# A change to a kernel

A Trainium2 kernel in raw Bass. Each change is traced through the code before it is run; then its result is given, and at the end why.

## The reference

~~~python
import numpy as np
import jax
import jax.numpy as jnp
def _softmax(x, axis=-1):
    return jax.nn.softmax(x, axis=axis)
def _gelu(x):
    return jax.nn.gelu(x, approximate=True)
def _silu(x):
    return jax.nn.silu(x)
def _sigmoid(x):
    return jax.nn.sigmoid(x)
def _layernorm(x, axis=-1, eps=1e-05):
    m = jnp.mean(x, axis=axis, keepdims=True)
    v = jnp.var(x, axis=axis, keepdims=True)
    return (x - m) / jnp.sqrt(v + eps)
def _scatter_add(tgt, idx, src, axis=0):
    return tgt.at[idx].add(src)
def _segment_sum(src, seg, n):
    return jax.ops.segment_sum(src, seg, n)
kernel_name = 'mk_gnn_ffn_d1_gnn_r8_130099'
def setup_inputs(seed: int=0):
    np.random.seed(seed)
    _w = jnp.asarray
    def _rec_inputs():
        import jax
        import jax.numpy as jnp
        _gk = jax.random.key(seed)
        x = -0.0006008 + 1.001 * jax.random.normal(jax.random.fold_in(_gk, 1), (6250, 256), jnp.float32)
        _s = jax.random.randint(jax.random.fold_in(_gk, 2), (50000,), 0, 6250, jnp.int32)
        _d = jax.random.randint(jax.random.fold_in(_gk, 3), (50000,), 0, 6250, jnp.int32)
        _loop = jnp.arange(6250, dtype=jnp.int32)
        src = jnp.concatenate([_s, _d, _loop])
        dst = jnp.concatenate([_d, _s, _loop])
        _o = jnp.argsort(dst, stable=True)
        src = src[_o]
        dst = dst[_o]
        return (x, src, dst)
    x, src, dst = _rec_inputs()
    def _L0_gnn_setup():
        import jax, jax.numpy as jnp
        import numpy as np
        N_NODES = 1250
        N_EDGES = 20000
        D = 256
        P = 2.0
        key = jax.random.key(seed)
        k1, k2, k3, k4 = jax.random.split(key, 4)
        X = jax.random.normal(k1, (N_NODES, D), dtype=jnp.float32)
        edge_index = jax.random.randint(k2, (2, N_EDGES), 0, N_NODES, dtype=jnp.int64)
        scale = 1.0 / np.sqrt(D)
        W_root = jax.random.normal(k3, (D, D), dtype=jnp.float32) * scale
        W_neigh = jax.random.normal(k4, (D, D), dtype=jnp.float32) * scale
        b = jnp.zeros((D,), dtype=jnp.float32)
        return {'X': X, 'edge_index': edge_index, 'W_root': W_root, 'W_neigh': W_neigh, 'b': b}
    _L0_gnn_all = _L0_gnn_setup()
    _L0_gnn_in = {k: v for k, v in _L0_gnn_all.items() if k in ('W_root', 'W_neigh', 'b')}
    del _L0_gnn_all
    def _L0_ffn_setup():
        import jax, jax.numpy as jnp
        import numpy as np
        E, D, H, TOP_K = (6, 256, 256, 2)
        ROUTER_H = D // 2
        key = jax.random.key(seed)
        ks = jax.random.split(key, 12)
        s = 1.0 / np.sqrt(D)
        sh = 1.0 / np.sqrt(H)
        sr = 1.0 / np.sqrt(ROUTER_H)
        return {'features': jax.random.normal(ks[0], (8, 512, D), dtype=jnp.float32), 'router_w1': jax.random.uniform(ks[1], (D, ROUTER_H), jnp.float32, -s, s), 'router_b1': jnp.zeros((ROUTER_H,), jnp.float32), 'router_w2': jax.random.uniform(ks[2], (ROUTER_H, E), jnp.float32, -sr, sr), 'router_b2': jnp.zeros((E,), jnp.float32), 'expert_w1': jax.random.uniform(ks[3], (E, D, H), jnp.float32, -s, s), 'expert_b1': jnp.zeros((E, H), jnp.float32), 'expert_w2': jax.random.uniform(ks[4], (E, H, H), jnp.float32, -sh, sh), 'expert_b2': jnp.zeros((E, H), jnp.float32), 'expert_w3': jax.random.uniform(ks[5], (E, H, D), jnp.float32, -sh, sh), 'expert_b3': jnp.zeros((E, D), jnp.float32)}
    _L0_ffn_all = _L0_ffn_setup()
    _L0_ffn_in = {k: v for k, v in _L0_ffn_all.items() if k in ('router_w1', 'router_b1', 'router_w2', 'router_b2', 'expert_w1', 'expert_b1', 'expert_w2', 'expert_b2', 'expert_w3', 'expert_b3')}
    del _L0_ffn_all
    return {'x': x, 'src': src, 'dst': dst, 'L0_gnn_W_root': _L0_gnn_in['W_root'], 'L0_gnn_W_neigh': _L0_gnn_in['W_neigh'], 'L0_gnn_b': _L0_gnn_in['b'], 'L0_ffn_router_w1': _L0_ffn_in['router_w1'], 'L0_ffn_router_b1': _L0_ffn_in['router_b1'], 'L0_ffn_router_w2': _L0_ffn_in['router_w2'], 'L0_ffn_router_b2': _L0_ffn_in['router_b2'], 'L0_ffn_expert_w1': _L0_ffn_in['expert_w1'], 'L0_ffn_expert_b1': _L0_ffn_in['expert_b1'], 'L0_ffn_expert_w2': _L0_ffn_in['expert_w2'], 'L0_ffn_expert_b2': _L0_ffn_in['expert_b2'], 'L0_ffn_expert_w3': _L0_ffn_in['expert_w3'], 'L0_ffn_expert_b3': _L0_ffn_in['expert_b3']}
def reference(x, src, dst, L0_gnn_W_root, L0_gnn_W_neigh, L0_gnn_b, L0_ffn_router_w1, L0_ffn_router_b1, L0_ffn_router_w2, L0_ffn_router_b2, L0_ffn_expert_w1, L0_ffn_expert_b1, L0_ffn_expert_w2, L0_ffn_expert_b2, L0_ffn_expert_w3, L0_ffn_expert_b3):
    import jax
    import jax.numpy as jnp
    def _L0_gnn_ref(X, edge_index, W_root, W_neigh, b):
        import jax, jax.numpy as jnp
        import numpy as np
        N_NODES = 1250
        N_EDGES = 20000
        D = 256
        P = 2.0
        n = X.shape[0]
        row, col = (edge_index[0], edge_index[1])
        ones = jnp.ones((row.shape[0],), dtype=X.dtype)
        deg = jax.ops.segment_sum(ones, row, num_segments=n)
        denom = jnp.maximum(deg, 1.0)[:, None]
        neigh_sum = jax.ops.segment_sum(X[col], row, num_segments=n)
        neigh_mean = neigh_sum / denom
        H = jax.nn.relu(X @ W_root + neigh_mean @ W_neigh + b)
        diffs = jnp.abs(H[row] - H[col]) ** P
        gg = jax.ops.segment_sum(diffs, row, num_segments=n) / denom
        return jnp.tanh(gg)
    def _L0_ffn_ref(features, router_w1, router_b1, router_w2, router_b2, expert_w1, expert_b1, expert_w2, expert_b2, expert_w3, expert_b3):
        import jax, jax.numpy as jnp
        import numpy as np
        E, D, H, TOP_K = (6, 256, 256, 2)
        ROUTER_H = D // 2
        rh = jax.nn.relu(features @ router_w1 + router_b1)
        expert_logits = jax.nn.softmax(rh @ router_w2 + router_b2, axis=-1)
        top_w, top_i = jax.lax.top_k(expert_logits, TOP_K)
        routing_weights = jax.nn.softmax(top_w, axis=-1)
        h1 = jax.nn.relu(jnp.einsum('bsd,edh->bseh', features, expert_w1) + expert_b1)
        h2 = jax.nn.relu(jnp.einsum('bseh,ehf->bsef', h1, expert_w2) + expert_b2)
        expert_out = jnp.einsum('bsef,efo->bseo', h2, expert_w3) + expert_b3
        sel = jnp.take_along_axis(expert_out, top_i[:, :, :, None], axis=2)
        combined = jnp.sum(sel * routing_weights[..., None], axis=2)
        return combined
    edge_index = jnp.stack([src, dst])
    x = x + _L0_gnn_ref(_layernorm(x, axis=-1), edge_index, L0_gnn_W_root, L0_gnn_W_neigh, L0_gnn_b)
    x = x + _L0_ffn_ref(_layernorm(x, axis=-1)[None], L0_ffn_router_w1, L0_ffn_router_b1, L0_ffn_router_w2, L0_ffn_router_b2, L0_ffn_expert_w1, L0_ffn_expert_b1, L0_ffn_expert_w2, L0_ffn_expert_b2, L0_ffn_expert_w3, L0_ffn_expert_b3)[0]
    return x
_drawn_inputs = setup_inputs
def setup_inputs(seed=0):
    import zlib
    import numpy as np
    out = dict(_drawn_inputs(seed))
    spreads = {'L0_gnn_b': (0.0, 0.1),
     'L0_ffn_router_b1': (0.0, 0.1),
     'L0_ffn_router_b2': (0.0, 0.1),
     'L0_ffn_expert_b1': (0.0, 0.767),
     'L0_ffn_expert_b2': (0.0, 0.325),
     'L0_ffn_expert_b3': (0.0, 0.1)}
    factors = {}
    for name, (base, spread) in spreads.items():
        noise = np.random.default_rng([zlib.crc32(name.encode()), seed]).standard_normal(out[name].shape)
        drawn = base * np.exp(spread * noise) if base else spread * noise
        out[name] = jnp.asarray(drawn.astype(out[name].dtype))
    for name, factor in factors.items():
        out[name] = (out[name] * factor).astype(out[name].dtype)
    return out
~~~

## The kernel

This version passes the check below. Parts that the changes do not touch are left out, as marked.

~~~python
from contextlib import ExitStack
import concourse.bass as bass
from concourse import mybir
F32 = mybir.dt.float32
F16 = mybir.dt.float16
I32 = mybir.dt.int32
U32 = mybir.dt.uint32
ALU = mybir.AluOpType
ACT = mybir.ActivationFunctionType
AX_X = mybir.AxisListType.X
P = 128
EPS = 1e-5
SQUARES = 6
HOTS = 6
BANKS = 4
LAG = 3
TOP_PAD = 8
GROUP = 4
# ... lines 19 to 24 left out
class Queue:
    def __init__(self, lane):
        self.steps, self.lane, self.seen = [], lane, {}
    def put(self, issue, after=(), lane=None, by=1):
        waits = []
        for other, value in after:
            if self.seen.get(id(other), 0) < value:
                self.seen[id(other)] = value
                waits.append((other.sem, value))
        lane = lane or self.lane
        self.steps.append((waits, issue, lane.sem, by))
        return lane.add(by)
    def dma(self, lane, out, in_, after=()):
        return self.put(lambda e: e.dma_start(out, in_), after, lane, 16)
    def prepare(self, issue, after=()):
        self.steps.append(([(other.sem, value) for other, value in after], issue, None, 0))
    def wait(self, event):
        self.steps.append(([(event[0].sem, event[1])], None, None, 0))
# ... lines 43 to 50 left out
def gnn_moe_kernel(nc, x, src, dst, w_root, w_neigh, b_gnn, rw1, rb1, rw2, rb2,
                   ew1, eb1, ew2, eb2, ew3, eb3, out):
    N, D = x.shape
    E = src.shape[0]
    NE, _, HID = ew1.shape
    RH = rw1.shape[1]
    KD = D // P
    KH = HID // P
    NB = -(-N // P)
# ... lines 60 to 69 left out
    NT = ((E + C * NB * (R8 - 1)) // R8 + NB * (RT - 1)) // RT
# ... lines 71 to 77 left out
    with ExitStack() as ctx:
# ... lines 79 to 83 left out
        h_table = nc.dram_tensor("h_table", [NB * P, D], F32, kind="Internal").ap()
# ... lines 85 to 101 left out
        free = node[:, :, :].rearrange("p b d -> p (b d)")
# ... lines 103 to 117 left out
        upto, count, nrow, cum, row0, base, before, move = (take_cb() for _ in range(8))
# ... lines 119 to 124 left out
        ident = sb("ident", [P, P])
        below = sb("below", [P, P])
        ones = sb("ones", [P, P])
# ... lines 128 to 138 left out
        stats = sb("stats", [P, NB, 6])
        mv = sb("mv", [P, NB, 2])
        rstd = sb("rstd", [P, NB])
# ... lines 142 to 148 left out
        ps = [ctx.enter_context(nc.psum_tensor(f"ps{i}", [P, 512], F32)) for i in range(8)]
# ... lines 150 to 218 left out
        v_shift, v_picks, v_term, t_place = {}, {}, {}, {}
# ... lines 220 to 283 left out
        at = 0
# ... lines 285 to 360 left out
        def layer_norm_steps(stat_events, b0=0, n=NB):
            var, root, quot = (nsc[:, i, b0:b0 + n] for i in range(3))
            v0 = dve.put(lambda e: e.tensor_scalar(var, mv[:, b0:b0 + n, 1], EPS, None, ALU.add), after=stat_events)
            a0 = act.put(lambda e: e.activation(root, var, ACT.Sqrt), after=[v0])
            yield a0
            v1 = dve.put(lambda e: e.reciprocal(quot, root), after=[a0])
            v1 = dve.put(lambda e: e.tensor_tensor(quot, quot, var, ALU.mult), after=[v1])
            v1 = dve.put(lambda e: e.tensor_tensor(root, root, quot, ALU.add), after=[v1])
            v1 = dve.put(lambda e: e.tensor_scalar(root, root, 0.5, None, ALU.mult), after=[v1])
            yield dve.put(lambda e: e.reciprocal(rstd[:, b0:b0 + n], root), after=[v1])
        stat = [dve.put(lambda e, b=b: e.bn_stats(stats[:, b, :], node[:, b, :]), after=[got_x]) for b in range(NB)]
        v = [dve.put(lambda e, b=b: e.bn_aggr(mv[:, b, :], stats[:, b, :]), after=[stat[b]]) for b in range(NB)]
        _, v_rstd = layer_norm_steps(v)
        l_tab = lane("l_tab")
        CH = 7
        xn_at = {}
        def root_product(b):
            for j in range(KD):
                pe.put(lambda e, b=b, j=j: e.matmul(ps[6 + b % 2][:, 0:D], lhs[:, b % 2, j * P:(j + 1) * P],
                                                    wg[:, j, :], start=(j == 0), stop=False),
                       after=[moved[b], got_wg] + ([r_at[b - 2]] if b >= 2 else []))
            prod[b] = pe.put(lambda e, b=b: e.matmul(ps[6 + b % 2][:, 0:D], ones[0:1, :], bg[:, :],
                                                     start=False, stop=True))
            r_at[b] = act.put(lambda e, b=b: e.activation(node[:, b, :], ps[6 + b % 2][:, 0:D], ACT.Copy),
                              after=[prod[b], xn_written])
        for b in range(NB):
            xn_at[b] = v_xn = dve.put(lambda e, b=b: e.tensor_scalar(node[:, b, :], node[:, b, :], mv[:, b, 0:1], rstd[:, b:b + 1],
                                                          ALU.subtract, ALU.mult), after=[v_rstd])
            if b % CH == CH - 1 or b == NB - 1:
                b0 = b - b % CH
                xn_written = sp.dma(l_tab, xn_table[b0 * P:(b + 1) * P, :].rearrange("(b p) d -> p b d", p=P),
                                    node[:, b0:b + 1, :], after=[v_xn])
        turned, moved, prod, r_at = {}, {}, {}, {}
        def root_block(b):
            if b < NB:
                for j in range(KD):
                    turned[b] = pe.put(lambda e, j=j: e.transpose(ps[4 + b % 2][:, j * P:(j + 1) * P],
                                                                  node[:, b, j * P:(j + 1) * P], ident[:, :]),
                                       after=[xn_at[b], c_id] + ([moved[b - 2]] if b >= 2 else []))
                moved[b] = act.put(lambda e: e.activation(lhs[:, b % 2, 0:D], ps[4 + b % 2][:, 0:D], ACT.Copy),
# ... lines 401 to 404 left out
        whole, rest = divmod(NT, P)
# ... lines 406 to 408 left out
        if rest:
            listed = sp.dma(l_list, loaded_tiles[0:rest, whole, :], tiles_of[whole * P:NT, :])
        per = 512 // P
        for j in range(TJ):
            n = min(P, NT - j * P)
            t_list = pe.put(lambda e, j=j, n=n: e.transpose(
                ps[j // per][:, (j % per) * P:(j % per) * P + n], loaded_tiles[0:n, j, :], ident[0:n, 0:n]),
# ... lines 416 to 426 left out
        def edge_pass(table, table_written, width, first, square, beside=None):
            ready = dve.put(lambda e: e.memset(acc, 0.0), after=first + [scattered])
# ... lines 429 to 436 left out
            def add(k):
                def issue(e):
                    block = acc[:, bass.ds(place_of[k], width)]
                    return e.tensor_tensor(block, ps[k % BANKS][:, 0:width], block, ALU.add)
                added[k] = dve.put(issue, after=[summed[k], added.get(k - 1, ready)])
            for k in range(NT + LAG):
                if LAG <= k:
                    load_offset(k - LAG)
                if k < NT:
                    def free(depth):
# ... lines 447 to 449 left out
                    got[k] = pool.put(lambda e, k=k, row=row: e.indirect_dma_start(
                        out=row, out_offset=None, in_=table,
                        in_offset=bass.IndirectOffsetOnAxis(ap=idx[:, k:k + 1], axis=0)),
                        after=[v_idx, table_written] + free(ring), lane=l_row[slot], by=16)
                    hot_at[k] = dve.put(lambda e, k=k: e.tensor_scalar(
                        hot[:, k % HOTS, :], iota[:, :], local[:, k:k + 1], None, ALU.is_equal),
                        after=[v_local, c_iota] + free(HOTS))
                    need = [got[k], hot_at[k]]
                    moving, total = rows1[:, slot, :], ps[k % BANKS][:, 0:width]
                    if square:
                        squared[k] = act.put(lambda e, row=row, sq=sq: e.activation(rows2[:, sq, :], row, ACT.Square),
                                             after=[got[k]] + free(SQUARES))
                        need.append(squared[k])
                        moving = rows2[:, slot:sq + 1:sq - slot, :]
                        total = total.rearrange("p (a w) -> p a w", a=2)
                    need += [added[k - BANKS]] if k >= BANKS else list(first)
                    summed[k] = pe.put(lambda e, k=k, moving=moving, total=total: e.matmul(
                        total, hot[:, k % HOTS, :], moving, start=True, stop=True), after=need)
# ... lines 468 to 478 left out
        turned, moved, prod, h_at, v_mean, h_written = {}, {}, {}, {}, {}, None
# ... lines 480 to 483 left out
        def neighbour_product(b):
            nonlocal h_written
            for j in range(KD):
                prod[b] = pe.put(lambda e, b=b, j=j: e.matmul(
                    ps[HD + b % HD][:, 0:D], left[:, b % HD, j * P:(j + 1) * P], wg[:, KD + j, :],
                    start=(j == 0), stop=(j == KD - 1)), after=[moved[b]] + ([h_at[b - HD]] if b >= HD else []))
# ... lines 490 to 492 left out
            h_at[b] = act.put(lambda e, b=b: e.activation(node[:, b, :], pre[:, b % HD, :], ACT.Relu),
                              after=[v_pre])
            if b % CH == CH - 1 or b == NB - 1:
                b0 = b - b % CH
                h_written = sp.dma(l_tab, h_table[b0 * P:(b + 1) * P, :].rearrange("(b p) d -> p b d", p=P),
                                   node[:, b0:b + 1, :], after=[h_at[b], xn_written])
        for b in range(NB + 1):
            if b < NB:
                v_mean[b] = dve.put(lambda e, b=b: e.tensor_scalar(
                    mean[:, b % HD, :], by_block[:, b, 0:D], rden[:, b:b + 1], None, ALU.mult),
                    after=[v_rden] + ([turned[b - HD]] if b >= HD else []))
                for j in range(KD):
                    turned[b] = pe.put(lambda e, b=b, j=j: e.transpose(
                        ps[b % HD][:, j * P:(j + 1) * P], mean[:, b % HD, j * P:(j + 1) * P], ident[:, :]),
                        after=[v_mean[b]] + ([moved[b - HD]] if b >= HD else [sums1]))
                moved[b] = act.put(lambda e, b=b: e.activation(left[:, b % HD, :], ps[b % HD][:, 0:D], ACT.Copy),
# ... lines 509 to 511 left out
        sums2 = edge_pass(h_table, h_written, W2, [h_at[NB - 1], prod[NB - 1]], True)
        groups = [range(g, min(g + GROUP, NB)) for g in range(0, NB, GROUP)]
        cut = [0, 5, 10, len(groups)]
        chunks = [range(groups[i][0], groups[j - 1][-1] + 1) for i, j in zip(cut, cut[1:])]
        tiles_in = [(2 * P * len(c) + NE * (P - 1)) // P for c in chunks]
        tile0 = [sum(tiles_in[:s]) for s in range(len(chunks) + 1)]
        XT = tile0[-1]
        CB, CT = max(len(c) for c in chunks), max(tiles_in)
        assert CT <= P
        W12 = KD * HID + KH * HID + 2 * KH
        REC = W12 + KH * D + D
        at = 0
# ... lines 524 to 537 left out
        r1 = carve(KD, RH)
        r2 = carve(NE)
        NBR = 2 * NE * KH + 1
        bias_rows = carve(P)[0:NBR, :]
        row_b2 = carve(NE)[0:1, :]
        bias_cols = carve(NBR)
        br1 = bias_cols[:, 2 * NE * KH:NBR]
        xn = [carve(GROUP, D) for _ in range(2)]
        xnT = [carve(GROUP, KD, P) for _ in range(2)]
        rh = carve(GROUP * P)
        logits = carve(NB, TOP_PAD)
        gate = carve(2, NB)
        y_row = carve(2, NB, dt=U32)
        shift = carve(NB)
        lane_no = carve(1)
        routed = -(-at // W2)
        tok = carve(XT, dt=U32)
        rec_at = carve(XT, dt=I32)
        top, top_i, pick = (carve(CB, TOP_PAD) for _ in range(3))
        scal = carve(6, CB)
        chosen = carve(2, CB)
        picked = carve(2, NE * CB)
        member, total, cumul, place = (carve(NE * CB) for _ in range(4))
        spot, lane_f, tile_f = (carve(2, CB) for _ in range(3))
        spot_i, part_i = (carve(2 * CB, dt=I32) for _ in range(2))
        ex = carve(8, NE)
        ex_i = carve(NE, dt=I32)
        tile_hot = carve(CB * CT).bitcast(F16)
        past = carve(CT, NE - 1)
        sorting = -(-at // W2)
        row_b3 = carve(NE * D)[0:1, :]
        records = carve(NE, REC)
        records_flat = records.rearrange("p a b -> p (a b)")
        loaded = -(-at // W2)
        xT = carve(2, KD * P)
        h1, h2 = carve(KH * P), carve(KH * P)
        YB, YG, XR = 3, 6, 4
        y_out = carve(YB, D)
        y_in = carve(YG, D)
        assert at <= NB * W2
        wbuf = arena[:, 0:2 * W12].rearrange("p (r w) -> p r w", r=2)
        xg = arena[:, 2 * W12:2 * W12 + XR * D].rearrange("p (r d) -> p r d", r=XR)
        lane_hot = arena[:, 4 * 4 * D:4 * 4 * D + CB * P // 2].bitcast(F16).rearrange("p (b m) -> p b m", b=CB)
        assert 4 * 4 * D + CB * P <= SLOTS * W1 + 2 * D and 2 * W12 + XR * D <= 4 * 4 * D
        xn_at, xn_out, turned2, moved2, rh_at, log_ps, log_at, xnT_read = ({} for _ in range(8))
        sorted_at, gate_at, ready = {}, {}, {}
# ... lines 584 to 586 left out
        def load_router():
            clear = [x1_at[routed]]
            sp.dma(l_rw, r1, rw1.rearrange("(k p) n -> p k n", p=P), after=clear)
            sp.dma(l_rw, r2, rw2)
            sp.dma(l_rw, bias_rows[0:NE * KH, :], eb1.rearrange("e (k p) -> (e k) p", p=P))
# ... lines 592 to 600 stand in the diff
        def load_experts():
            clear = [x1_at[loaded]]
            for ex_ in range(NE):
                for at_, a in ((0, ew1), (KD * HID, ew2), (W12, ew3)):
                    sp.dma(l_ew, records[:, ex_, at_:at_ + KH * D].rearrange("p (k n) -> p k n", k=KH),
                           a[ex_].rearrange("(k p) n -> p k n", p=P), after=clear)
            ready["ew"] = sp.dma(l_ew, row_b3, eb3.rearrange("(a e) n -> a (e n)", a=1))
        def spread_biases():
            b3_at = {}
            clear = [x1_at[loaded]]
            for i in range(2):
                a = act.put(lambda e, i=i: e.activation(
                    records[:, :, W12 - 2 * KH + i * KH:W12 - KH + i * KH],
# ... lines 614 to 675 stand in the diff
            b0, n = blocks[0], len(blocks)
            lg = logits[:, b0:b0 + n, :]
            shape = [P, n, TOP_PAD]
            top_u = top_i.bitcast(U32)
            pk = pick[:, 0:n, :]
            s_sum, s_p1, s_p2, s_w1, s_w2, s_d = (scal[:, i, 0:n] for i in range(6))
            v = log_at[blocks[-1] // GROUP]
            was = [sorted_at[s - 1]] if s else [x1_at[sorting]]
            for i in range(n):
                v_t = dve.put(lambda e, i=i: e.max(top[:, i, :], lg[:, i, :]), after=[v] + was)
            yield
            for i in range(n):
                v_t = dve.put(lambda e, i=i: e.max_index(top_u[:, i, :], top[:, i, :], lg[:, i, :]), after=[v_t])
            yield
# ... lines 690 to 694 left out
            yield
            v = dve.put(lambda e: e.tensor_reduce(s_sum, pk[:, :, 0:NE], AX_X, ALU.add), after=[a])
            v = dve.put(lambda e: e.reciprocal(s_p1, s_sum), after=[v])
            v = dve.put(lambda e: e.tensor_tensor(s_p2, s_p2, s_p1, ALU.mult), after=[a2, v])
# ... lines 699 to 702 left out
            by_expert = [P, NE, n]
            is_ = [picked[:, c, 0:NE * n].rearrange("p (a b) -> p a b", a=NE) for c in range(2)]
            mem, tot, cum, plc = (t[:, 0:NE * n].rearrange("p (a b) -> p a b", a=NE)
                                  for t in (member, total, cumul, place))
            for c in range(2):
                v_is = dve.put(lambda e, c=c: e.tensor_tensor(
# ... lines 709 to 724 stand in the diff
            yield
            v = dve.put(lambda e: e.memset(prev[:, 0:1], 0.0), after=[v])
            v = dve.put(lambda e: e.tensor_copy(prev[:, 1:NE], cum[:, 0:NE - 1, n - 1]), after=[v])
            v = dve.put(lambda e: e.tensor_tensor(own, cum[:, :, n - 1], prev, ALU.subtract), after=[v])
            v = dve.put(lambda e: e.tensor_scalar(ex_i, own, float(P - 1), None, ALU.add), after=[v])
            v = dve.put(lambda e: e.tensor_scalar(ex_i, ex_i, 7, None, ALU.logical_shift_right), after=[v])
            v = dve.put(lambda e: e.tensor_copy(tiles, ex_i), after=[v])
            v = dve.put(lambda e: e.tensor_tensor_scan(upto_t, tiles, tiles, 0.0, ALU.add, ALU.bypass), after=[v])
            v = dve.put(lambda e: e.tensor_tensor(first_t, upto_t, tiles, ALU.subtract), after=[v])
            v = dve.put(lambda e: e.scalar_tensor_tensor(off, first_t, float(P), prev, ALU.mult, ALU.subtract),
                        after=[v])
            yield
# ... lines 737 to 743 stand in the diff
            for c in range(2):
                v = dve.put(lambda e, c=c: e.tensor_reduce(spot[:, c, 0:n], is_[c].rearrange("p a b -> p b a"),
                                                           AX_X, ALU.add), after=[v_p])
            spots = spot_i.rearrange("p (c b) -> p c b", c=2)[:, :, 0:n]
            parts = part_i.rearrange("p (c b) -> p c b", c=2)[:, :, 0:n]
            v = dve.put(lambda e: e.tensor_copy(y_row[:, :, b0:b0 + n], spot[:, :, 0:n]), after=[v])
            yield
# ... lines 751 to 753 left out
            v = dve.put(lambda e: e.tensor_scalar(parts, spots, 7, None, ALU.logical_shift_right), after=[v])
            v = dve.put(lambda e: e.tensor_copy(tile_f[:, :, 0:n], parts), after=[v])
            v = dve.put(lambda e: e.tensor_tensor(
                past[:, 0:nt, :], iota[:, 0:nt].unsqueeze(2).to_broadcast([P, nt, NE - 1]),
                upto_t[:, 0:NE - 1].unsqueeze(1).to_broadcast([P, nt, NE - 1]), ALU.is_ge), after=[v])
# ... lines 759 to 765 stand in the diff
            for c in range(2):
                yield
                v = dve.put(lambda e, c=c: e.tensor_tensor(
                    th[:, 1, :, :], iota[:, 0:nt].unsqueeze(1).to_broadcast(wide),
                    tile_f[:, c, 0:n].unsqueeze(2).to_broadcast(wide), ALU.is_equal), after=[v] + hot_read)
                dve.put(lambda e: e.tensor_scalar(th[:, 0, :, :], th[:, 1, :, :], lane_no, None, ALU.mult),
                        after=[v, ready["token"]])
                v = dve.put(lambda e: e.tensor_tensor(
                    th[:, 1, :, :], th[:, 1, :, :], iota[:, b0:b0 + n].unsqueeze(2).to_broadcast(wide), ALU.mult),
                    after=[dve.lane.add(0)])
                yield
                v = dve.put(lambda e, c=c: e.tensor_tensor(
                    lane_hot[:, 0:n, :], iota[:, :].unsqueeze(1).to_broadcast([P, n, P]),
# ... lines 779 to 791 stand in the diff
        l_xr = [lane("l_xr0"), lane("l_xr1")]
        xr = arena[:, 0:2 * XG * D].rearrange("p (h r d) -> p h r d", h=2, r=XG)
        XD = 8
        mid = arena[:, 2 * XG * D:2 * XG * D + XD * D].rearrange("p (r d) -> p r d", d=D)
        x1_at, tanh_at, prod_at, got_xr, stat = {}, {}, {}, {}, {}
        v_half = dve.put(lambda e: e.tensor_scalar(deg[:, :], deg[:, :], 0.5, None, ALU.mult), after=[sums2, v_rden])
        def reload_x(g):
            b, nb = g * XG, min(XG, NB - g * XG)
            full = min(nb, NB - 1 - b)
            free = [x1_at[b - XG - 1]] if g >= 2 else [sums2]
            if full:
                got_xr[g] = sp.dma(l_xr[g % 2], xr[:, g % 2, 0:full, :],
                                   x[b * P:(b + full) * P, :].rearrange("(b p) d -> p b d", p=P), after=free)
            if full < nb:
                zr = pool.put(lambda e: e.memset(xr[:, g % 2, full, :], 0.0), after=free)
                got_xr[g] = sp.dma(l_xr[g % 2], xr[0:LAST, g % 2, full, :], x[(NB - 1) * P:N, :], after=[zr])
        def half_products(b):
            t1 = mid[:, b % XD, :]
            v = dve.put(lambda e: e.scalar_tensor_tensor(t1, node[:, b, :], deg[:, b:b + 1], sq[:, b, 0:D],
                                                         ALU.mult, ALU.subtract),
                        after=[v_half, h_at[NB - 1]] + ([x1_at[b - XD]] if b >= XD else []))
            prod_at[b] = pool.put(lambda e: e.tensor_tensor(t1, t1, node[:, b, :], ALU.mult), after=[v])
        def finish_x1(b):
            t1 = mid[:, b % XD, :]
            v = dve.put(lambda e: e.scalar_tensor_tensor(t1, t1, 2.0, sq[:, b, D:W2], ALU.mult, ALU.add),
                        after=[prod_at[b]])
            tanh_at[b] = act.put(lambda e: e.activation(t1, t1, ACT.Tanh, scale=rden[:, b:b + 1]), after=[v])
        def add_x(b):
            g, i = divmod(b, XG)
            x1_at[b] = pool.put(lambda e: e.tensor_tensor(node[:, b, :], mid[:, b % XD, :], xr[:, g % 2, i, :],
                                                          ALU.add), after=[tanh_at[b], got_xr[g], prod_at[b]])
        def stats_x1(b):
            stat[b] = dve.put(lambda e: e.bn_stats(stats[:, b, :], node[:, b, :]), after=[x1_at[b]])
        routing, sorting_now, started, asked = [], [], 0, False
        def behind(done):
            nonlocal started, asked
            if done >= routed and not asked:
                load_router()
                asked = True
            if sorting_now and next(sorting_now[0], "end") == "end":
                sorting_now.pop(0)
            if done % 2 == 0 and done < NB - 1:
# ... lines 834 to 846 stand in the diff
        SKEW = 2
        for i in range(NB + 3 * SKEW):
            b = i - 2 * SKEW
            if 0 <= b < NB:
                add_x(b)
# ... lines 852 to 854 left out
                    load_experts()
            if i < NB:
                half_products(i)
            if 0 <= i - SKEW < NB:
                finish_x1(i - SKEW)
# ... lines 860 to 868 stand in the diff
        l_y = [lane(f"l_y{i}") for i in range(YB)]
        l_back = [lane(f"l_back{i}") for i in range(YG)]
        l_out = lane("l_out")
        got_x1, turned, moved, copied, t1_at, h1_at, t2_at, h2_at, t3_at, y_at, y_sent = ({} for _ in range(11))
        dve_rec, pe_rec = {}, {}
        chunk_of = [s for s, c in enumerate(tiles_in) for _ in range(c)]
        def record_of(k, engine, kept):
            def issue(e):
                kept[k] = nc.values_load(rec_at[0:1, k:k + 1], engines=[engine], min_val=0, max_val=(NE - 1) * REC,
                                         skip_runtime_bounds_check_because="a tile's expert is below NE")
            return issue
        def fetch(k):
            s = chunk_of[k]
            last = chunks[s][-1] // GROUP
            got_x1[k] = pool.put(lambda e: e.indirect_dma_start(
                out=xg[:, k % XR, :], out_offset=None, in_=xn_table,
                in_offset=bass.IndirectOffsetOnAxis(ap=tok[:, k:k + 1], axis=0)),
                after=[sorted_at[s], xn_out[last], xn_out[last - 1], done1] + ([turned[k - XR]] if k >= XR else []),
                lane=l_x[k % XR], by=16)
# ... lines 888 to 896 stand in the diff
            copied[k] = dve.put(lambda e: e.tensor_copy(wbuf[:, k % 2, :], records_flat[:, bass.ds(dve_rec[k], W12)]),
                                after=[ready["records"], done1] + ([h2_at[k - 2]] if k >= 2 else []))
        def layer(k, bank, left_at, moving, free, out_h, out_free, bias_at):
            for m in range(KH):
                for j in range(KD):
                    left = left_at + j * HID + m * P
                    t = pe.put(lambda e, m=m, j=j, left=left: e.matmul(
                        ps[bank][:, m * P:(m + 1) * P], wbuf[:, k % 2, left:left + P], moving[:, j * P:(j + 1) * P],
                        start=(j == 0), stop=(j == KD - 1)), after=free)
            for m in range(KH):
                a = act.put(lambda e, m=m: e.activation(
                    out_h[:, m * P:(m + 1) * P], ps[bank][:, m * P:(m + 1) * P], ACT.Relu,
                    bias=wbuf[:, k % 2, bias_at + m:bias_at + m + 1]), after=[t] + out_free)
# ... lines 910 to 931 stand in the diff
        back, added = {}, {}
        def bring_back(b):
            s = [b in c for c in chunks].index(True)
            for c in range(2):
                i = 2 * b + c
                back[i] = pool.put(lambda e, c=c, i=i: e.indirect_dma_start(
                    out=y_in[:, i % YG, :], out_offset=None, in_=y_table[s],
                    in_offset=bass.IndirectOffsetOnAxis(ap=y_row[:, c, b:b + 1], axis=0)),
                    after=[y_sent[tile0[s + 1] - 1 - j] for j in range(YB)] + [done1]
                    + ([added[i - YG]] if i >= YG else []), lane=l_back[i % YG], by=16)
        def add_back(b):
            nonlocal stored
            for c in range(2):
                i = 2 * b + c
                added[i] = dve.put(lambda e, c=c, i=i: e.scalar_tensor_tensor(
                    node[:, b, :], y_in[:, i % YG, :], gate[:, c, b:b + 1], node[:, b, :], ALU.mult, ALU.add),
                    after=[back[i]] + ([added[i - 1]] if c else []))
            g = b // GROUP
            if b == groups[g][-1]:
                b0 = groups[g][0]
                full = b + 1 if b < NB - 1 else b
                if full > b0:
                    stored = sp.dma(l_out, out[b0 * P:full * P, :].rearrange("(b p) d -> p b d", p=P),
                                    node[:, b0:full, :], after=[added[i]])
# ... lines 956 to 961 left out
        for k in range(2):
            turn(k)
            weights(k)
        layer1(0)
# ... lines 966 to 975 stand in the diff
            if k + 1 < XT:
                layer1(k + 1)
            if k:
                finish(k - 1)
# ... lines 980 to 985 stand in the diff
                before_ = chunks[s - 1]
                space = (tiles_in[s] - 4) / len(before_)
                for i, b in enumerate(before_):
                    at_ = 4 + int(i * space)
# ... lines 990 to 994 left out
        for i, b in enumerate(chunks[-1]):
# ... lines 996 to 999 left out
        for done in (stored, h_written, seg_out, list_zeroed, scattered, *xn_out.values(), *y_sent.values()):
            sp.wait(done)
# ... lines 1002 to 1020 left out
def kernel(**inputs):
# ... lines 1022 to 1026 left out
    for name in _INS:
        a = np.ascontiguousarray(inputs[name])
        arrays[f"in_{name}"] = a
        args.append(nc.dram_tensor(f"in_{name}", a.shape, mybir.dt.from_np(a.dtype), kind="ExternalInput").ap())
    args.append(nc.dram_tensor("result", arrays["in_x"].shape, F32, kind="ExternalOutput").ap())
    gnn_moe_kernel(nc, *args)
    done = run_bass_kernel_spmd(nc, [arrays], core_ids=[0])
    return done.results[0]["result"]
~~~

## The check

Each version is built for the chip and then run in the instruction-level simulator with its race detector on. The run must end, and the outputs must be finite and agree with the reference within bounds. A version can fail by a data race, a semaphore race, a deadlock, NaN or inf, wrong values, a read of memory that it has not written, or a refusal by the build. The simulator fills memory that was never written with NaN and refuses most reads of bytes that still belong to an earlier tile. The race detector takes semaphore waits and drains, with what follows from them, as order. Queue order serves between TensorE's matmuls and transposes, except in the row-tile case below; on another engine it does not order a compute instruction's write after an earlier compute instruction's read, whatever the distance. It also counts as data races, when nothing orders them, two engines on one PSUM bank and 32-partition quadrant, reads included; two matmuls from different row tiles of one tiling mode into one bank and quadrant; and two Pool instructions in which different Q7 cores both read or both write the same 16 partitions, the cores being counted from each operand's start partition. A wait on an engine's compute instruction covers its earlier compute instructions. Most reads of SBUF or PSUM bytes last written under another tensor's name are refused, padding included.

## Change 1, to the kernel above

~~~diff
--- before.py
+++ after.py
@@ -592,9 +592,9 @@
             sp.dma(l_rw, bias_rows[NE * KH:2 * NE * KH, :], eb2.rearrange("e (k p) -> (e k) p", p=P))
             sp.dma(l_rw, bias_rows[2 * NE * KH:NBR, :], rb1.rearrange("(a n) -> a n", a=1))
             ready["rw"] = sp.dma(l_rw, row_b2, rb2.rearrange("(a n) -> a n", a=1))
-            t = pe.put(lambda e: e.transpose(ps[2][:, 0:NBR], bias_rows, ident[0:NBR, 0:NBR]),
+            t = pe.put(lambda e: e.transpose(ps[5][:, 0:NBR], bias_rows, ident[0:NBR, 0:NBR]),
                        after=[ready["rw"], sums2])
-            ready["bias"] = act.put(lambda e: e.activation(bias_cols, ps[2][:, 0:NBR], ACT.Copy), after=[t])
+            ready["bias"] = act.put(lambda e: e.activation(bias_cols, ps[5][:, 0:NBR], ACT.Copy), after=[t])
             ready["pad"] = dve.put(lambda e: e.memset(logits, -1e30), after=clear)
             ready["token"] = pool.put(lambda e: e.iota(lane_no, [[0, 1]], base=0, channel_multiplier=1,
                                                        allow_small_or_imprecise_dtypes=True), after=clear)
@@ -614,62 +614,71 @@
                     bias_cols[:, i * NE * KH:(i + 1) * NE * KH].rearrange("p (e k) -> p e k", e=NE), ACT.Copy),
                     after=clear + [ready["bias"]])
             for ex_ in range(NE):
-                t = pe.put(lambda e, ex_=ex_: e.matmul(ps[4 + ex_ % 2][:, 0:D], ones[0:1, :],
+                t = pe.put(lambda e, ex_=ex_: e.matmul(ps[ex_ % 2][:, 0:D], ones[0:1, :],
                                                        row_b3[:, ex_ * D:(ex_ + 1) * D], start=True, stop=True),
                            after=[ready["ew"], sums2] + ([b3_at[ex_ - 2]] if ex_ >= 2 else []))
                 b3_at[ex_] = act.put(lambda e, ex_=ex_: e.activation(
-                    records[:, ex_, W12 + KH * D:REC], ps[4 + ex_ % 2][:, 0:D], ACT.Copy), after=[t])
+                    records[:, ex_, W12 + KH * D:REC], ps[ex_ % 2][:, 0:D], ACT.Copy), after=[t])
             ready["records"] = b3_at[NE - 1]
-        def route(g):
+        scale_at = {}
+        def route(g, done):
             blocks = groups[g]
             b0, n = blocks[0], len(blocks)
-            for b in blocks:
-                v = dve.put(lambda e, b=b: e.bn_aggr(mv[:, b, :], stats[:, b, :]), after=[stat[b]])
-            rest = layer_norm_steps([v], b0, n)
-            next(rest)
-            yield
-            v_rstd = next(rest)
-            v_shift = dve.put(lambda e: e.scalar_tensor_tensor(
-                shift[:, b0:b0 + n], mv[:, b0:b0 + n, 0], -1.0, rstd[:, b0:b0 + n], ALU.mult, ALU.mult),
-                after=[v_rstd])
+            if g not in scale_at:
+                z = max(h for h in range(g, len(groups)) if groups[h][-1] <= done)
+                m = groups[z][-1] + 1 - b0
+                scale_at.update((h, None) for h in range(g, z + 1))
+                for b in range(b0, b0 + m):
+                    v = dve.put(lambda e, b=b: e.bn_aggr(mv[:, b, :], stats[:, b, :]), after=[stat[b]])
+                rest = layer_norm_steps([v], b0, m)
+                next(rest)
+                yield
+                v = next(rest)
+                v = dve.put(lambda e: e.scalar_tensor_tensor(
+                    shift[:, b0:b0 + m], mv[:, b0:b0 + m, 0], -1.0, rstd[:, b0:b0 + m], ALU.mult, ALU.mult),
+                    after=[v])
+                scale_at.update((h, v) for h in range(g, z + 1))
+            else:
+                yield
             for i, b in enumerate(blocks):
                 xn_at[g] = act.put(lambda e, i=i, b=b: e.activation(
                     xn[g % 2][:, i, :], node[:, b, :], ACT.Identity, bias=shift[:, b:b + 1], scale=rstd[:, b:b + 1]),
-                    after=[v_shift, x1_at[routed]] + ([turned2[g - 2], xn_out[g - 2]] if g >= 2 else []))
+                    after=[scale_at[g], x1_at[routed]] + ([turned2[g - 2], xn_out[g - 2]] if g >= 2 else []))
             yield
             xn_out[g] = sp.dma(l_xn[g % 2], xn_table[b0 * P:(b0 + n) * P, :].rearrange("(b p) d -> p b d", p=P),
                                xn[g % 2][:, 0:n, :], after=[xn_at[g], sums2])
             for j in range(0, n, 2):
-                bank, m = ps[j // 2], min(2, n - j)
+                bank, m = ps[4], min(2, n - j)
+                free = [moved] if j else [moved2[g - 1]] if g else [sums2]
                 for i in range(m):
                     for k in range(KD):
                         at = (i * KD + k) * P
                         turned2[g] = pe.put(lambda e, i=i, j=j, k=k, at=at, bank=bank: e.transpose(
                             bank[:, at:at + P], xn[g % 2][:, j + i, k * P:(k + 1) * P], ident[:, :]),
-                            after=[xn_at[g]] + ([moved2[g - 1]] if g else [sums2]))
+                            after=[xn_at[g]] + free)
                 moved = act.put(lambda e, j=j, m=m, bank=bank: e.activation(
                     xnT[g % 2][:, j:j + m, :, :].rearrange("p b k m -> p (b k m)"), bank[:, 0:m * D], ACT.Copy),
                     after=[turned2[g]] + ([xnT_read[g - 2]] if g >= 2 else []))
             moved2[g] = moved
             yield
             for k in range(KD):
-                t = pe.put(lambda e, k=k: e.matmul(ps[2][:, 0:n * P], r1[:, k, :], xnT[g % 2][:, 0:n, k, :],
+                t = pe.put(lambda e, k=k: e.matmul(ps[5][:, 0:n * P], r1[:, k, :], xnT[g % 2][:, 0:n, k, :],
                                                    start=(k == 0), stop=(k == KD - 1)),
                            after=[moved2[g], ready["bias"]] + ([rh_at[g - 1]] if g else []))
             xnT_read[g] = t
-            rh_at[g] = act.put(lambda e: e.activation(rh[:, 0:n * P], ps[2][:, 0:n * P], ACT.Relu, bias=br1),
+            rh_at[g] = act.put(lambda e: e.activation(rh[:, 0:n * P], ps[5][:, 0:n * P], ACT.Relu, bias=br1),
                                after=[t] + ([log_ps[g - 1]] if g else []))
             yield
             for i in range(n):
-                pe.put(lambda e, i=i: e.matmul(ps[3][:, i * TOP_PAD:i * TOP_PAD + NE], rh[:, i * P:(i + 1) * P], r2,
+                pe.put(lambda e, i=i: e.matmul(ps[6][:, i * TOP_PAD:i * TOP_PAD + NE], rh[:, i * P:(i + 1) * P], r2,
                                                start=True, stop=False),
                        after=[rh_at[g]] + ([log_at[g - 1]] if g else []))
-                log_ps[g] = pe.put(lambda e, i=i: e.matmul(ps[3][:, i * TOP_PAD:i * TOP_PAD + NE], ones[0:1, :],
+                log_ps[g] = pe.put(lambda e, i=i: e.matmul(ps[6][:, i * TOP_PAD:i * TOP_PAD + NE], ones[0:1, :],
                                                            row_b2, start=False, stop=True))
             yield
             log_at[g] = dve.put(lambda e: e.tensor_copy(
                 logits[:, b0:b0 + n, 0:NE],
-                ps[3][:, 0:n * TOP_PAD].rearrange("p (i m) -> p i m", m=TOP_PAD)[:, :, 0:NE]),
+                ps[6][:, 0:n * TOP_PAD].rearrange("p (i m) -> p i m", m=TOP_PAD)[:, :, 0:NE]),
                 after=[log_ps[g], ready["pad"]])
         def sort_chunk(s):
             blocks, nt = chunks[s], tiles_in[s]
@@ -709,16 +718,16 @@
                     is_[c], iota[:, 0:NE].unsqueeze(2).to_broadcast(by_expert),
                     chosen[:, c, 0:n].unsqueeze(1).to_broadcast(by_expert), ALU.is_equal), after=[v])
             v_m = dve.put(lambda e: e.tensor_tensor(mem, is_[0], is_[1], ALU.add), after=[v_is])
-            t_b = pe.put(lambda e: e.matmul(ps[6][:, 0:NE * n], below[:, :], member[:, 0:NE * n],
+            t_b = pe.put(lambda e: e.matmul(ps[7][:, 0:NE * n], below[:, :], member[:, 0:NE * n],
                                             start=True, stop=True), after=[v_m, sums2] + was)
-            t_a = pe.put(lambda e: e.matmul(ps[7][:, 0:NE * n], ones[:, :], member[:, 0:NE * n],
+            t_a = pe.put(lambda e: e.matmul(ps[7][:, 256:256 + NE * n], ones[:, :], member[:, 0:NE * n],
                                             start=True, stop=True))
             yield
             v = dve.put(lambda e: e.tensor_scalar(s_w1, s_w2, 1.0, None, ALU.add), after=[a])
             v = dve.put(lambda e: e.reciprocal(gate[:, 0, b0:b0 + n], s_w1), after=[v])
             gate_at[s] = dve.put(lambda e: e.tensor_tensor(gate[:, 1, b0:b0 + n], s_w2, gate[:, 0, b0:b0 + n],
                                                            ALU.mult), after=[v])
-            v = dve.put(lambda e: e.tensor_copy(total[:, 0:NE * n], ps[7][:, 0:NE * n]), after=[t_a])
+            v = dve.put(lambda e: e.tensor_copy(total[:, 0:NE * n], ps[7][:, 256:256 + NE * n]), after=[t_a])
             v = dve.put(lambda e: e.tensor_tensor_scan(cumul[:, 0:NE * n], total[:, 0:NE * n], total[:, 0:NE * n],
                                                        0.0, ALU.add, ALU.bypass), after=[v])
             prev, own, tiles, upto_t, first_t, off = (ex[:, i, :] for i in range(6))
@@ -737,7 +746,7 @@
             v = dve.put(lambda e: e.tensor_tensor(plc, cum, tot, ALU.subtract), after=[v])
             v = dve.put(lambda e: e.tensor_tensor(plc, plc, off.unsqueeze(2).to_broadcast(by_expert), ALU.add),
                         after=[v])
-            v = dve.put(lambda e: e.tensor_tensor(place[:, 0:NE * n], place[:, 0:NE * n], ps[6][:, 0:NE * n],
+            v = dve.put(lambda e: e.tensor_tensor(place[:, 0:NE * n], place[:, 0:NE * n], ps[7][:, 0:NE * n],
                                                   ALU.add), after=[v, t_b])
             for c in range(2):
                 v_p = dve.put(lambda e, c=c: e.tensor_tensor(is_[c], is_[c], plc, ALU.mult), after=[v])
@@ -759,7 +768,7 @@
             v = dve.put(lambda e: e.tensor_reduce(cumul[:, 0:nt], past[:, 0:nt, :], AX_X, ALU.add), after=[v])
             v = ready["rec", s] = dve.put(lambda e: e.tensor_scalar(
                 rec_at[:, tile0[s]:tile0[s] + nt], cumul[:, 0:nt], float(REC), None, ALU.mult), after=[v])
-            assert NB <= 2048
+            assert NB <= 2048 and NE * CB <= 256
             th = tile_hot[:, 0:2 * n * nt].rearrange("p (a b j) -> p a b j", a=2, b=n)
             wide = [P, n, nt]
             hot_read = []
@@ -779,13 +788,13 @@
                     lane_f[:, c, 0:n].unsqueeze(2).to_broadcast([P, n, P]), ALU.is_equal), after=[v, sums2])
                 for i in range(n):
                     t = pe.put(lambda e, c=c, i=i: e.matmul(
-                        ps[6][:, 0:2 * nt].rearrange("p (a j) -> p a j", a=2), lane_hot[:, i, :], th[:, :, i, :],
+                        ps[7][:, 0:2 * nt].rearrange("p (a j) -> p a j", a=2), lane_hot[:, i, :], th[:, :, i, :],
                         start=(c == 0 and i == 0), stop=(c == 1 and i == n - 1)), after=[v])
                 hot_read = [t]
             yield
-            v = dve.put(lambda e: e.tensor_copy(cumul[:, 0:nt], ps[6][:, 0:nt]), after=[t])
+            v = dve.put(lambda e: e.tensor_copy(cumul[:, 0:nt], ps[7][:, 0:nt]), after=[t])
             sorted_at[s] = dve.put(lambda e: e.scalar_tensor_tensor(
-                tok[:, tile0[s]:tile0[s] + nt], ps[6][:, nt:2 * nt], float(P), cumul[:, 0:nt], ALU.mult, ALU.add),
+                tok[:, tile0[s]:tile0[s] + nt], ps[7][:, nt:2 * nt], float(P), cumul[:, 0:nt], ALU.mult, ALU.add),
                 after=[v])
         sq = acc.rearrange("p (b w) -> p b w", w=W2)
         XG = 4
@@ -834,13 +843,13 @@
                 return
             under_way = list(routing)
             if asked and started < len(groups) and groups[started][-1] <= done:
-                routing.append(route(started))
+                routing.append(route(started, done))
                 next(routing[-1])
                 started += 1
             for r in under_way:
                 if next(r, "end") == "end":
                     routing.remove(r)
-                    if started - len(routing) in cut[1:-1]:
+                    if started - len(routing) in cut[1:]:
                         sorting_now.append(sort_chunk(cut.index(started - len(routing)) - 1))
         reload_x(0)
         reload_x(1)
@@ -860,9 +869,9 @@
             if i >= 3 * SKEW:
                 stats_x1(i - 3 * SKEW)
                 behind(i - 3 * SKEW)
-        while routing or started < len(groups):
+        spread_biases()
+        while 0 not in sorted_at:
             behind(NB - 1)
-        spread_biases()
         done1 = x1_at[NB - 1]
         y_table = [nc.dram_tensor(f"y_table{s}", [c * P, D], F32, kind="Internal").ap() for s, c in enumerate(tiles_in)]
         l_x = [lane(f"l_x{i}") for i in range(XR)]
@@ -888,9 +897,9 @@
         def turn(k):
             for j in range(KD):
                 turned[k] = pe.put(lambda e, j=j: e.transpose(
-                    ps[k % 2][:, j * P:(j + 1) * P], xg[:, k % XR, j * P:(j + 1) * P], ident[:, :]),
-                    after=[got_x1[k]] + ([moved[k - 2]] if k >= 2 else [moved2[len(groups) - 1]]))
-            moved[k] = act.put(lambda e: e.activation(xT[:, k % 2, :], ps[k % 2][:, 0:D], ACT.Copy),
+                    ps[0][:, j * P:(j + 1) * P], xg[:, k % XR, j * P:(j + 1) * P], ident[:, :]),
+                    after=[got_x1[k]] + ([moved[k - 1]] if k else [ready["records"]]))
+            moved[k] = act.put(lambda e: e.activation(xT[:, k % 2, :], ps[0][:, 0:D], ACT.Copy),
                                after=[turned[k], done1] + ([t1_at[k - 2]] if k >= 2 else []))
         def weights(k):
             dve.prepare(record_of(k, mybir.EngineType.DVE, dve_rec), after=[ready["rec", chunk_of[k]]])
@@ -910,22 +919,22 @@
             return t, a
         def layer1(k):
             t1_at[k], h1_at[k] = layer(
-                k, 2, 0, xT[:, k % 2, :], [moved[k], copied[k]] + ([h1_at[k - 1]] if k else [rh_at[len(groups) - 1]]),
+                k, 1, 0, xT[:, k % 2, :], [moved[k], copied[k]] + ([h1_at[k - 1]] if k else []),
                 h1, [t2_at[k - 1]] if k else [done1], W12 - 2 * KH)
         def layer2(k):
             t2_at[k], h2_at[k] = layer(
-                k, 3, KD * HID, h1, [h1_at[k]] + ([h2_at[k - 1]] if k else [log_at[len(groups) - 1]]),
+                k, 2, KD * HID, h1, [h1_at[k]] + ([h2_at[k - 1]] if k else []),
                 h2, [t3_at[k - 1]] if k else [done1], W12 - KH)
         def layer3(k):
             pe.prepare(record_of(k, mybir.EngineType.PE, pe_rec), after=[ready["rec", chunk_of[k]]])
             for j in range(KH):
                 t3_at[k] = pe.put(lambda e, j=j: e.matmul(
-                    ps[4 + k % 2][:, 0:D], h2[:, j * P:(j + 1) * P],
+                    ps[3][:, 0:D], h2[:, j * P:(j + 1) * P],
                     records_flat[:, bass.ds(pe_rec[k] + (W12 + j * D), D)], start=(j == 0), stop=(j == KH - 1)),
-                    after=[h2_at[k], ready["records"]] + ([y_at[k - 2]] if k >= 2 else []))
+                    after=[h2_at[k], ready["records"]] + ([y_at[k - 1]] if k else []))
         def finish(k):
             y_at[k] = dve.put(lambda e: e.tensor_tensor(
-                y_out[:, k % YB, :], ps[4 + k % 2][:, 0:D], records_flat[:, bass.ds(dve_rec[k] + (W12 + KH * D), D)],
+                y_out[:, k % YB, :], ps[3][:, 0:D], records_flat[:, bass.ds(dve_rec[k] + (W12 + KH * D), D)],
                 ALU.add), after=[t3_at[k], done1] + ([y_sent[k - YB]] if k >= YB else []))
             s = chunk_of[k]
             y_sent[k] = sp.dma(l_y[k % YB], y_table[s][(k - tile0[s]) * P:(k - tile0[s] + 1) * P, :], y_out[:, k % YB, :], after=[y_at[k]])
@@ -966,10 +975,6 @@
         for k in range(XT):
             s = chunk_of[k]
             j = k - tile0[s]
-            if k == 2:
-                sorting_now.append(sort_chunk(len(chunks) - 1))
-            if sorting_now and next(sorting_now[0], "end") == "end":
-                sorting_now.pop(0)
             if k + 2 < XT:
                 turn(k + 2)
             layer2(k)
@@ -980,6 +985,8 @@
             if k + 2 < XT:
                 weights(k + 2)
             layer3(k)
+            if sorting_now or routing or started < len(groups):
+                behind(NB - 1)
             if k + AHEAD < XT:
                 fetch(k + AHEAD)
             if s:
~~~

### Trace

1. The hunks, in order.
- `load_router`: the bias transpose and its ACT copy move from `ps[2]` to `ps[5]`.
- `spread_biases`: banks 4 and 5 become 0 and 1.
- `route(g, done)`: one layer-norm scale batch now covers groups g to z, with a new dict `scale_at`, a width `m`, and `shift[:, b0:b0 + m]`. Transposes use `ps[4]` only, the hidden product `ps[5]`, the logits `ps[6]`.
- `sort_chunk`: `below` product to `ps[7]` columns 0 up, `ones` product to `ps[7]` columns 256 up, token sums to `ps[7]`, and a new assert.
- `behind`: passes `done`, and `cut[1:]` replaces `cut[1:-1]`.
- After the x1 loop: `spread_biases()` moves first, and the loop ends when `0 in sorted_at`.
- Experts: `turn` uses `ps[0]`, layer 1 `ps[1]`, layer 2 `ps[2]`, layer 3 `ps[3]`. Waits on the last group's `moved2`, `rh_at` and `log_at` go away.
- Main loop: the explicit sort of the last chunk is replaced by `behind(NB - 1)` after `layer3(k)`.

2. Sizes. N=6250 gives NB=49 and 13 groups, the last holding only block 48. Chunks are blocks 0-19, 20-39 and 40-48. `tiles_in` is 45, 45, 23, so XT=113, CB=20, CT=45. NE*CB=120, within the new assert; 256+120=376 columns fits the 512 of a bank.

3. Bias transpose on bank 5. It waits `ready["rw"]` and `sums2`. The second edge pass starts after `h_at[NB - 1], prod[NB - 1]`, so earlier users of banks 4-7 are behind `sums2`. The first hidden product waits `ready["bias"]`, the ACT read of that bank. Closed.

4. Bank 4 with both halves of a group. For g=0, j=0 waits `sums2`; ACT copies; j=2 takes `free = [moved]`, the copy just issued. For g=1, j=0 waits `moved2[0]`, the last copy of group 0. PE therefore never writes bank 4 during an ACT read. Group g is stepped before g+1 in `under_way`, so `moved2[g - 1]` exists. Closed.

5. Banks 5 and 6 in `route`. The hidden product waits `rh_at[g - 1]`, and the logits wait `log_at[g - 1]`. Group 0 of logits waits `rh_at[0]`, which descends from `sums2`. No overlap was found.

6. Bank 7 in `sort_chunk`. `t_b` and `t_a` each are single start-and-stop matmuls on disjoint columns. The `first_mm` of the second clears bits, not data (the Trainium skill, "PSUM — Partial Sum Buffer"), so `t_b`'s result survives. The DVE copy waits `t_a`, later on PE than `t_b`. The token matmuls wait a DVE value later than the `place` addition that reads the bank. The next chunk waits `sorted_at[s - 1]` through `was`. Closed.

7. Batch handling in `route`, first trip. Route g starts with, say, `groups[z][-1] <= done` and z=g: m=4. With z=g+1 it would be 8. `scale_at` is None for g..z until the second step of route g. Route g+1 is appended in the call where route g makes its second step, and only yields there; its `after=[scale_at[g]]` is read one call later, when the value is real. Event timing is fine.

8. Are the lambdas' free variables stable? `Queue.put` stores `issue` in `self.steps`. It is not called there: `copied[k]` reads `dve_rec[k]`, which is filled only when an earlier prepared step is issued. So issue happens after the generators have run on, and free names are read at that time. The new line is

`v = dve.put(lambda e: e.scalar_tensor_tensor(shift[:, b0:b0 + m], mv[:, b0:b0 + m, 0], -1.0, rstd[:, b0:b0 + m], ...`

There is no `m=m`. Later in the same generator frame comes `bank, m = ps[4], min(2, n - j)`, which rebinds that same `m`. For n=4 the loop runs j=0 (m=2) and j=2 (m=2). At issue m is 2, whether the batch was 4, 8 or more blocks.

9. Do the other steps of the batch suffer too? `layer_norm_steps([v], b0, m)` receives the number as its parameter `n`, so `rstd` covers all m blocks. The `bn_aggr` lambda binds `b=b`. The ACT copy binds `m=m`. Only `shift` is short.

10. Consequence for group 0: blocks 0-3, `shift[:, 0:2]` written. The ACT `Identity` for blocks 2 and 3 takes `bias=shift[:, b:b + 1]` from columns 2 and 3, which no instruction writes as shifts. In a two-group batch blocks 4-7 get none either. Block 48 in a batch of its own is right, as m is 1 there.

11. What do those bytes hold? `assert at <= NB * W2` with `sq = acc.rearrange(...)` shows the carved region lying in `acc`; `shift` is carved before `routed`. `acc` was memset to 0.0 and then filled with edge sums in the second pass, so the columns hold finite neighbour sums of H or H squared for early blocks. They are initialised, and under the same tensor if `carve` takes `acc`, whose body is left out. A NaN or an unwritten read is not indicated. The old `acc` writers are DVE instructions before the `scale_at` event, so the read is ordered and no race arises.

12. Numeric effect: half or more of the blocks have xn = x1*rstd plus a sum of neighbour features instead of -mean*rstd. That shifts all 256 features by one per-token constant, often several units. Router logits and expert outputs change well past a tolerance. Token tables stay valid, since selection still counts two experts per token, so no index leaves its range.

13. Expert banks. `turn(0)` waits `ready["records"]`, the last ACT read of bank 0 or 1. `layer1(0)` waits `copied[0]`, which waits the same. Banks 2 and 3 were edge-pass banks, behind `sums2`. Later tiles wait `moved[k - 1]`, `h1_at[k - 1]`, `h2_at[k - 1]`, `y_at[k - 1]`; `finish(k - 1)` is called before `layer3(k)`. These hold, and they are disjoint from banks 4-7 where routing goes on.

14. Progress. After `0 in sorted_at`, `behind` runs once per k. Chunk 1 is needed near k=45 less the prefetch distance, and chunk 2 near k=90. Few groups remain and a sort is about a dozen steps. `AHEAD` is left out, but the margin is large. `lane_hot` starts at column 4096 of `arena` and `xg` ends by the assert at or below it, so concurrent sorting does not touch `wbuf` or `xg`.

15. Weighing. No race or cycle was found in the bank reshuffle. The rebinding of `m` is certain on every schedule and leaves finite, stale biases in most blocks. The forecast is wrong values; the residual doubt is whether the stale bytes might be reported otherwise.

Verdict before the run: it gives wrong values (chance of passing: 4 in 100).

### Result

The version gave wrong values.

~~~text
output 0 (6250, 256): relative error 4.940e-01 (under 2e-2 is asked for); farthest at (547, 189): -10.226546287536621 for -0.33911454677581787
~~~

## Trying a fix

Steps 8 to 10 name the fault: `m` is unbound in the `shift` lambda. The farthest element, row 547, lies in block 4, whose offset came out wrong; 4.940e-01 fits such offsets in many blocks. The repair must freeze the batch width when the step is queued.

~~~diff
--- before.py
+++ after.py
@@ -635,5 +635,5 @@
                 yield
                 v = next(rest)
-                v = dve.put(lambda e: e.scalar_tensor_tensor(
+                v = dve.put(lambda e, m=m: e.scalar_tensor_tensor(
                     shift[:, b0:b0 + m], mv[:, b0:b0 + m, 0], -1.0, rstd[:, b0:b0 + m], ALU.mult, ALU.mult),
                     after=[v])
~~~

With `m=m`, the instruction covers every block of its batch, and each later `Identity` waits on its event through `scale_at`. `b0` is never rebound in `route`, and the transpose and copy lambdas bind `at`, `bank` and `m` already. The wider write stays inside `shift`, behind the same waits, so no new race is expected. What remains is a second numeric fault in the bank moves or the later sorting, which the printed waits do not suggest. Chance of passing: 94 in 100.

The patched version passed the check.

The run confirms that binding `m` at queueing time was all that the failing version lacked; the patched version was not run on a chip. The patch cures the fault: each queued shift step now covers its whole batch, with no wait added and no part of the change given up. Binding is not the only repair: a name for the batch width that `route` never rebinds would serve as well. The printed lambdas show no other place to mend. One pass does not test each bank move alone, nor the contents of the stale columns.

## Why change 1 failed

The deciding rule is Python's: a lambda reads an unbound local of its enclosing function when it is called, and `Queue.put` only stores it. The rule comes from the language and the printed code; the message shows only wrong values. Before the change the slice used `n`, which `route` never rebinds, and the printed lambdas that needed `m` took it through `m=m`. A chip would be harmed as well, since the emitted instruction itself covers too few columns (not run).

The trace in hindsight. Steps 8 and 10 hold and decided it; the remark in step 10 on a two-group batch fits the block that the message points at. The finite error settles step 11's doubt about NaN or a refused read in this run. Step 11's "neighbour sums" as the stale contents is a guess, because `carve` and part of the layout are left out. Step 14's margin rests on the left-out `AHEAD`. The patched version, which keeps the bank moves of steps 3 to 6 and 13, passed.

To carry over. When a change puts a local name into a stored lambda that runs later, or rebinds a name that such a lambda reads, search the whole enclosing function or generator for rebindings of that name, loop heads included, and compare its value when the lambda runs with the intended one.
